# A change to a kernel

A Trainium2 kernel in raw Bass. Each change is traced through the code before it is run; then its result is given, and at the end why.

## The inputs

From the reference program:

~~~python
kernel_name = 'mk_metaformer_d1_conv_nchw384_r4_fc019b'
~~~

The reference program's inputs, by name, type and shape:

~~~text
x: float32 [1, 96, 48, 48]
L0_conv_w_qkv: float32 [288, 96]
L0_conv_b_qkv: float32 [288]
L0_conv_w_dw: float32 [288, 1, 3, 3]
L0_conv_b_dw: float32 [288]
L0_conv_w_proj: float32 [96, 96]
L0_conv_b_proj: float32 [96]
L0_conv_temperature: float32 [8, 1, 1]
L0_conv_a1: float32 [1]
L0_conv_a2: float32 [1]
L0_conv_a3: float32 [1]
L0_conv_a4: float32 [1]
L0_ffn_gate_w: float32 [96, 4]
L0_ffn_gate_b: float32 [4]
L0_ffn_w1: float32 [4, 96, 384]
L0_ffn_b1: float32 [4, 384]
L0_ffn_w2: float32 [4, 384, 96]
L0_ffn_b2: float32 [4, 96]
~~~

## The kernel

This version passes the check below. Parts that the changes do not touch are left out, as marked.

~~~python
import concourse.bass as bass
from concourse import mybir
from contextlib import ExitStack
F32 = mybir.dt.float32
F32R = mybir.dt.float32r
BF16 = mybir.dt.bfloat16
I32 = mybir.dt.int32
ALU = mybir.AluOpType
ACT = mybir.ActivationFunctionType
AX = mybir.AxisListType
C = 96
C1 = C + 1
IMG = 48
TOK = IMG * IMG
POOL = IMG // 2
PIX = POOL * POOL
PAD = POOL + 2
HEADS = 8
DH = C // HEADS
KEEP = (DH // 2, DH * 2 // 3, DH * 3 // 4, DH * 4 // 5)
CUTS = tuple(sorted(set(KEEP)))
NK = len(CUTS)
E = 4
HID = 4 * C
HT = HID // 128
NH = E * HT
BR = 5
BPX = BR * POOL
BLOCKS = (BPX,) * 4 + (PIX - 4 * BPX,)
NB = len(BLOCKS)
PH = 4
CH = PH * BPX
NT = NB * PH
NPAIR = NH // 2
LAG = 2
HB = 3
BANK = 512
HP = PIX // 2
TB = PIX // C
COLS = NB * CH
XW = C + E
P_QKV = 0
P_PROJ = P_QKV + 3 * C
P_PG = P_PROJ + C
P_PN = P_PG + E
P_GATE = P_PN + C1
P_DW = P_GATE + E
P_BDW = P_DW + 27
P_TEMP = P_BDW + 3
P_A = P_TEMP + 1
P_B2 = P_A + 4
P_END = P_B2 + E
K_ID = 0
K_BLK = K_ID + 128
K_THR = K_BLK + C
K_CEN = K_THR + DH * DH
K_GTHR = K_CEN + C
K_BG = K_GTHR + E * E
K_END = K_BG + E
S_RSQ = 0
S_NEG = S_RSQ + NT
S_EPS1 = S_NEG + NT
S_EPS2 = S_EPS1 + 1
S_END = S_EPS2 + NT
NORM_FLOOR = 1e-12
LN1_GROUPS = (0, PH, 2 * PH, NT)
XT_PIECES = (0, 4, 8, 14, NT)
Q, K, V = 0, 1, 2
QKV_ORDER = ((Q, 0), (K, 0), (V, 0), (Q, 1), (K, 1), (V, 1), (Q, 2), (Q, 3), (K, 2), (Q, 4), (K, 3), (K, 4),
             (V, 2), (V, 3), (V, 4))
QKV_BANKS = (0, 1, 2, 6, 7)
QK_TURNS = {Q: (1, 2), K: (0, 5)}
XG_CUTS = (0, 5, 8, 10, 11, 15, NT)
V_EARLY = 5
V_ROWS = (0, BR, POOL // 2)
WHOLE = (0, 1, 2, 3)
KEPT = 4
R_MAGIC = 1596536000.0
R_C0 = 1.6056
R_K = 0.375 ** 0.5
IDLE_START = 7
IDLE_TILES = 2
def projected(g, c):
    return QKV_ORDER.index((g, c)) + 1
def owner(k):
    return ((0, 1, 2, 0) if k < 3 * PH else (1, 1, 2, 2))[k % PH]
def owner2(k):
    return ((0, 1, 2, 0) if k < 2 * PH else (1, 2, 1, 2) if k < 3 * PH else (0, 1, 2, 2))[k % PH]
def owned(k, who, of):
    return sum(of(i) == who for i in range(k + 1))
def splits(n):
    return sum(i not in WHOLE for i in range(n + 1))
def finished(q):
    return tuple(e for e in range(E) if (HT * e + HT - 1) // 2 == q)
def build(nc, x, xt, par, b1, w1, w2, const, scratch, out):
    ctx = ExitStack()
    with ctx:
        def sb(name, shape, dt=F32):
            return ctx.enter_context(nc.sbuf_tensor(name, shape, dt))
        def sem(name):
            return ctx.enter_context(nc.semaphore(name))
        psum = ctx.enter_context(nc.psum_tensor("psum", [128, 8 * BANK], F32))
        def bank(b, rows=C, cols=BANK, at=0):
            return psum[0:rows, b * BANK + at:b * BANK + at + cols]
        xs = sb("xs", [C, COLS])
        pars = sb("pars", [C1, P_END])
        cst = sb("cst", [128, K_END])
        ident = cst[:, K_ID:K_ID + 128]
        steps = sb("steps", [128, S_END])
        idle_b = sb("idle_b", [128, BANK], BF16)
        w1s = sb("w1s", [C1, E * HID])
        w1_hi = sb("w1_hi", [C1, E * HID], F32R)
        w1_lo = sb("w1_lo", [C1, E * HID], F32R)
        w2s = sb("w2s", [128, NH * C])
        w2_hi = sb("w2_hi", [128, NH * C], F32R)
        w2_lo = sb("w2_lo", [128, NH * C], F32R)
        xte = sb("xte", [BPX, NT * C])
        x2t = sb("x2t", [BPX, NT * C])
        xnt = sb("xnt", [BPX, NT * C])
        g1 = sb("g1", [C, E])
        stats = sb("stats", [BPX, NT * 6])
        mv = sb("mv", [BPX, NT * 2])
        rs = {n: sb("rs_" + n, [BPX, NT]) for n in ("v", "nv", "s", "t", "u", "y", "z", "w", "r", "nmr")}
        xn = sb("xn", [C1, COLS])
        xn_hi = sb("xn_hi", [C1, COLS], F32R)
        xn_lo = sb("xn_lo", [C1, COLS], F32R)
        pooled = sb("pooled", [C, 3 * PAD * PAD])
        diag = sb("diag", [C, 18 * C])
        qkc = sb("qkc", [C, 2 * PIX])
        qkt = sb("qkt", [C, 2 * PIX])
        vc = sb("vc", [C, PIX])
        rqt = sb("rqt", [C, 1])
        warm = sb("warm", [C, 1])
        sqj = sb("sqj", [C, PIX])
        ssq = sb("ssq", [C, 3])
        norms = sb("norms", [C, 2])
        floored = sb("floored", [C, 2])
        rn = sb("rn", [C, 2])
        aw = sb("aw", [C, NK])
        rblk = sb("rblk", [C, C])
        sc_blk = sb("sc_blk", [C, C])
        sc = sb("sc", [C, DH])
        nmax = sb("nmax", [C, 1])
        ex = sb("ex", [C, DH])
        dif = sb("dif", [C, DH * DH])
        rank = sb("rank", [C, DH])
        kept = sb("kept", [C, NK * DH])
        ksum = sb("ksum", [C, NK])
        coef = sb("coef", [C, NK])
        scaled = sb("scaled", [C, NK * DH])
        att = sb("att", [C, C])
        weighed = sb("weighed", [C, NK * DH])
        att_t = sb("att_t", [C, C])
        go = sb("go", [C1, NB * BPX])
        pr = sb("pr", [C, PIX])
        gs = sb("gs", [BPX, NT * E])
        gm = sb("gm", [BPX, NT])
        gth = sb("gth", [BPX, NT * E])
        gnum = sb("gnum", [BPX, NT * E])
        gden = sb("gden", [BPX, NT * E])
        gex = sb("gex", [BPX, NT * E])
        gdif = sb("gdif", [BPX, NT * E * E])
        grank = sb("grank", [BPX, NT * E])
        gsum = sb("gsum", [BPX, 2 * NT])
        gate = sb("gate", [BPX, NT * E])
        gate_t = sb("gate_t", [NT * E, BPX])
        gb = sb("gb", [C, (NB - 1) * E * CH])
        hf = sb("hf", [128, HB * 2 * CH])
        h_hi = sb("h_hi", [128, HB * 2 * CH], F32R)
        h_lo = sb("h_lo", [128, HB * 2 * CH], F32R)
        y0 = pooled
        xt_in = [sem(f"xt_in{i}") for i in range(len(XT_PIECES) - 1)]
# ... lines 173 to 205 left out
        gb_in = [sem(f"gb_in{c}") for c in range(NB)]
        l1_done, gelu_done, h_split, l2_done = (sem(n) for n in ("l1_done", "gelu_done", "h_split", "l2_done"))
        last_l1, last_gelu, last_split = sem("last_l1"), sem("last_gelu"), sem("last_split")
        y0_done, kept_gated, y_gated = sem("y0_done"), sem("kept_gated"), sem("y_gated")
# ... lines 210 to 212 left out
        def padded(g):
            return pooled[:, g * PAD * PAD:(g + 1) * PAD * PAD].rearrange("p (a b) -> p a b", b=PAD)
        def tap(g, t, b):
            dy, dx = divmod(t, 3)
            r = b * POOL // 2 + dy
            return padded(g)[:, r:r + POOL // 2, dx:dx + POOL]
        def tap_all(g, t):
            dy, dx = divmod(t, 3)
            return padded(g)[:, dy:dy + POOL, dx:dx + POOL]
        def grid(ap):
            return ap.rearrange("p (a b) -> p a b", b=POOL)
        def half(ap, b, base=0):
            return ap[:, base + b * HP:base + (b + 1) * HP]
        def cols(ap, c, n=CH):
            return ap[:, c * n:(c + 1) * n]
        def phases(ap, c):
            return ap.rearrange("p (y n) -> p y n", y=PH)[:, :, 0:BLOCKS[c]]
        def block_of(ap, c):
            return phases(cols(ap, c), c)
        def out_of(b, c, rows=C):
            return phases(bank(b, rows, CH), c)
        def two_banks(b, c):
            return psum[:, b * BANK:(b + 2) * BANK].rearrange("p (j n) -> p j n", n=BANK)[:, :, 0:CH].rearrange(
                "p j (y n) -> p j y n", y=PH)[:, :, :, 0:BLOCKS[c]]
        def pair_of(ap, n):
            return cols(ap, n % HB, 2 * CH).rearrange("p (j y n) -> p j y n", j=2, y=PH)[:, :, :, 0:BLOCKS[n // NPAIR]]
        def by_tile(t, e=E):
            return t[:, :].rearrange("p (t e) -> p t e", e=e)
        def per_expert(t):
            return t.unsqueeze(2).broadcast_to([BPX, NT, E])
        def turn_bank(c):
            return (3, 5)[c % 2]
        def turn_bank2(c):
            return 6 + (c - 1) % 2 if c else 5
        def spread_gates(c):
            return cols(gb, c, E * CH) if c < NB - 1 else xn[0:C, 0:E * CH]
        def slot(g):
            return cols(qkt if g < KEPT else qkc, g % 2)
        def gates_of(c, e):
            return spread_gates(c).rearrange("p (y e n) -> p y e n", y=PH, e=E)[:, :, e, 0:BLOCKS[c]]
# ... lines 253 to 276 left out
        def _(pool):
            def diagonal(i, g, t):
                w = P_DW + 9 * g + t
                pool.tensor_scalar(diag[:, i * C:(i + 1) * C], ident[0:C, 0:C], pars[0:C, w:w + 1], None,
                                   ALU.mult).then_inc(diag_set, 1)
            def normalise(k, src, done):
                pool.tensor_scalar(xnt[:, k * C:(k + 1) * C], src[:, k * C:(k + 1) * C], rs["r"][:, k:k + 1],
                                   rs["nmr"][:, k:k + 1], ALU.mult, ALU.add).then_inc(done[2], 1)
            def w1_low(i):
                s = slice(i * HID, (i + 1) * HID)
                pool.wait_ge(w_hi, i + 1)
                pool.tensor_tensor(w1_lo[:, s], w1s[:, s], w1_hi[:, s].bitcast(F32), ALU.subtract).then_inc(w_lo, 1)
            pool.memset(xn[C:C1, 0:COLS // 2], 1.0).then_inc(xn_left, 1)
            pool.memset(pooled[:, :], 0.0).then_inc(border_set, 1)
# ... lines 291 to 318 left out
            for i in range(E):
                s = slice(i * HT * C, (i + 1) * HT * C)
                pool.tensor_tensor(w2_lo[:, s], w2s[:, s], w2_hi[:, s].bitcast(F32), ALU.subtract).then_inc(w_lo, 1)
            pool.wait_ge(ln2_rstd, 1)
            normalise(2, x2t, normed2)
# ... lines 324 to 328 left out
        def _(act):
# ... lines 330 to 333 left out
            def normalise(k, src, done):
                act.activation(xnt[:, k * C:(k + 1) * C], src[:, k * C:(k + 1) * C], ACT.Identity,
                               scale=rs["r"][:, k:k + 1], bias=rs["nmr"][:, k:k + 1]).then_inc(done[1], 1)
            def take(c):
                act.wait_ge(turned, c + 1)
                act.activation(block_of(xn, c)[0:C], out_of(turn_bank(c), c), ACT.Copy).then_inc(xn_ready, 1)
            def w1_high(i):
                s = slice(i * HID, (i + 1) * HID)
                act.activation(w1_hi[:, s], w1s[:, s], ACT.Copy).then_inc(w_hi, 1)
            def root1(i):
                z = slice(LN1_GROUPS[i], LN1_GROUPS[i + 1])
                act.wait_ge(ln1_var, z.stop)
                act.activation(rs["s"][:, z], mv[:, :].rearrange("p (t k) -> p t k", k=2)[:, z, 1], ACT.Sqrt,
                               bias=steps[0:BPX, S_EPS1:S_EPS1 + 1]).then_inc(ln1_root, 1)
# ... lines 348 to 374 left out
            def conv_bias(g):
                return pars[0:C, P_BDW + g:P_BDW + g + 1]
            def tap_weight(g, t):
                return pars[0:C, P_DW + 9 * g + t:P_DW + 9 * g + t + 1]
            def k_evict():
                act.wait_ge(kconv_done, 1)
                act.activation(half(qkc, 0, PIX), bank(3, cols=HP), ACT.Identity,
                               bias=conv_bias(K)).then_inc(k_ready, 1)
            def turn_copy(g, b, at):
                act.wait_ge(qkt_done, at)
                act.activation(half(qkt, b, g * PIX), bank(QK_TURNS[g][b], cols=HP), ACT.Copy).then_inc(qkt_copied, 1)
            def k_square(b):
                act.wait_ge(k_ready, b + 1)
                act.activation(half(sqj, b), half(qkc, b, PIX), ACT.Square, accum_out=ssq[:, 1 + b:2 + b]).then_inc(
                    k_squared, 1)
            act.wait_ge(pool_done, projected(Q, NB - 1))
            act.activation(grid(qkc[:, 0:PIX]), tap_all(Q, 0), ACT.Identity, scale=tap_weight(Q, 0),
                           bias=conv_bias(Q)).then_inc(q_first, 1)
            act.wait_ge(xn_left, 1)
            act.wait_ge(xn_right, 1)
            act.activation(xn_hi[C:C1, :], xn[C:C1, :], ACT.Copy).then_inc(hl_rows, 1)
            act.activation(xn_lo[C:C1, :], xn[C:C1, :], ACT.Copy, scale=0.0).then_inc(hl_rows, 1)
            act.wait_ge(w2_in, 16)
            act.activation(w2_hi[:, :], w2s[:, :], ACT.Copy).then_inc(w_hi, 1)
            k_evict()
            k_square(0)
            act.wait_ge(pool_done, projected(V, NB - 1))
            act.activation(grid(half(vc, 1)), tap(V, 0, 1), ACT.Identity, scale=tap_weight(V, 0),
                           bias=conv_bias(V)).then_inc(v_first, 1)
            act.wait_ge(q_tap, 8)
            act.wait_ge(k_squared, 1)
            act.activation(sqj[:, :], qkc[:, 0:PIX], ACT.Square, accum_out=ssq[:, 0:1]).then_inc(q_squared, 1)
            act.wait_ge(q_squared, 1)
            act.activation(norms[:, 0:1], ssq[:, 0:1], ACT.Sqrt).then_inc(q_root, 1)
            turn_copy(K, 0, 1)
            turn_copy(Q, 0, 2)
            turn_copy(Q, 1, 3)
            k_square(1)
            act.wait_ge(k_squared, 2)
            act.activation(norms[:, 1:2], ssq[:, 1:2], ACT.Sqrt, bias=ssq[:, 2:3]).then_inc(k_root, 1)
            act.wait_ge(warmed, 1)
            act.activation(warm[:, :], pars[0:C, P_TEMP:P_TEMP + 1], ACT.Exp, scale=0.0).then_inc(warmed, 1)
            act.wait_ge(nmax_done, 1)
            act.activation(ex[:, :], sc[:, :], ACT.Exp, bias=nmax[:, 0:1]).then_inc(exp_done, 1)
            act.wait_ge(warmed, 2)
            act.activation(warm[:, :], ssq[:, 0:1], ACT.Gelu)
            act.wait_ge(go_one, 1)
            def attended(b, i, j):
                act.wait_ge(av_done, b + 1)
                act.activation(go[0:C, i:j], bank((0, 2, 1)[b], cols=j - i), ACT.Gelu).then_inc(go_done, 1)
            def v_evict(i):
                act.wait_ge(vconv_done, i + 1)
                at, to = V_ROWS[i] * POOL, V_ROWS[i + 1] * POOL
                act.activation(vc[:, at:to], bank((7, 6)[i], cols=to - at), ACT.Identity, bias=conv_bias(V)).then_inc(
                    v_half, 1)
            v_evict(0)
            v_evict(1)
            attended(0, 0, BPX)
            attended(1, BPX, HP)
            attended(2, HP, PIX)
            def p_copy(b):
                act.wait_ge(proj_done, b + 1)
                act.activation(half(pr, b), bank((3, 6)[b], cols=HP), ACT.Copy).then_inc(proj_copied, 1)
            def take2(c):
                act.wait_ge(turned2, c + 1)
                act.activation(block_of(xn_hi, c)[0:C], out_of(turn_bank2(c), c), ACT.Copy).then_inc(xn2_hi, 1)
            def gelu(n):
                act.wait_ge(l1_done, n + 1)
                if n >= HB:
                    act.wait_ge(l2_done, 2 * (n - HB + 1))
                src = two_banks(n % 2 * 2, n // NPAIR)
                if n not in WHOLE:
                    act.activation(pair_of(h_hi, n), src, ACT.Gelu)
                act.activation(pair_of(hf, n), src, ACT.Gelu).then_inc(gelu_done, 1)
            def last_gelus(n):
                act.wait_ge(l2_done, 2 * (n - HB + 1))
                for j in range(2):
                    act.wait_ge(last_l1, j + 1)
                    src = two_banks(n % 2 * 2, n // NPAIR)[:, j]
                    act.activation(pair_of(h_hi, n)[:, j], src, ACT.Gelu)
                    act.activation(pair_of(hf, n)[:, j], src, ACT.Gelu).then_inc(last_gelu, 1)
            def keep(e):
                act.wait_ge(l2_done, HT * (e + 1))
                act.activation(cols(y0, e), bank(4 + e % 2, cols=CH), ACT.Identity,
                               bias=pars[0:C, P_B2 + e:P_B2 + e + 1]).then_inc(y0_done, 1)
            act.wait_ge(ln2_rstd, 1)
            normalise(1, x2t, normed2)
            take2(0)
            p_copy(0)
            p_copy(1)
            gelu(0)
            gelu(1)
            gelu(2)
            act.wait_ge(ln2_rstd, 2)
            for k in range(PH, NT):
                if owner2(k) == 1:
                    normalise(k, x2t, normed2)
            gelu(3)
            keep(0)
            act.wait_ge(gs_done, 1)
            act.activation(gth[:, :], gs[:, :], ACT.Tanh, scale=0.5).then_inc(tanh_done, 1)
            gelu(4)
            keep(1)
            take2(1)
            gelu(5)
            act.wait_ge(gate_turned, 1)
            act.activation(gate_t[:, :], bank(7, NT * E, BPX), ACT.Copy).then_inc(gate_copied, 1)
            gelu(6)
            keep(2)
            take2(2)
            gelu(7)
            keep(3)
            gelu(8)
            gelu(9)
            take2(3)
            gelu(10)
            gelu(11)
            take2(4)
            for n in range(12, NB * NPAIR - 1):
                gelu(n)
            last_gelus(NB * NPAIR - 1)
        @block.vector
        def _(dve):
            marks = [0]
            def mark(ins):
                marks[0] += 1
                ins.then_inc(dve_chain, 1)
                return marks[0]
            def need(n):
                dve.wait_ge(dve_chain, n)
            def rsqrt(b, z, rows, v, guard, op, done=None):
                at = {n: b[n][:, z] for n in b}
                n_cols = z.stop - z.start
                const = lambda of: steps[0:rows, of:of + n_cols]
                n = mark(dve.tensor_tensor(at["v"], v, const(guard), op))
                yield
                need(n)
                mark(dve.scalar_tensor_tensor(at["y"].bitcast(I32), at["v"].bitcast(I32), -0.5, const(S_RSQ), ALU.mult,
                                              ALU.add))
                n = mark(dve.tensor_tensor(at["nv"], at["v"], const(S_NEG), ALU.mult))
                yield
                need(n)
                n = mark(dve.tensor_tensor(at["s"], at["y"], at["y"], ALU.mult))
                yield
                need(n)
                n = mark(dve.tensor_tensor(at["t"], at["s"], at["nv"], ALU.mult))
                yield
                need(n)
                n = mark(dve.scalar_tensor_tensor(at["u"], at["t"], R_C0, at["t"], ALU.add, ALU.mult))
                mark(dve.scalar_tensor_tensor(at["s"], at["t"], R_C0, at["y"], ALU.add, ALU.mult))
                yield
                need(n)
                n = mark(dve.scalar_tensor_tensor(at["z"], at["t"], R_C0, at["u"], ALU.add, ALU.mult))
                yield
                need(n)
                n = mark(dve.scalar_tensor_tensor(at["w"], at["z"], 10 * R_K / 3, at["z"], ALU.add, ALU.mult))
                yield
                need(n)
                last = dve.scalar_tensor_tensor(at["r"], at["w"], 5 * R_K * R_K, at["s"], ALU.add, ALU.mult)
                if done:
                    last.then_inc(done, 1)
                    yield
                    dve.wait_ge(done, 1)
                else:
                    n = mark(last)
                    yield
                    need(n)
            def moments(z, which):
                return mv[:, :].rearrange("p (t k) -> p t k", k=2)[:, z, which]
            def less_mean(z, done):
                dve.scalar_tensor_tensor(rs["nmr"][:, z], moments(z, 0), -1.0, rs["r"][:, z], ALU.mult,
                                         ALU.mult).then_inc(done, 1)
            def stats1(k):
                if k in XT_PIECES:
                    dve.wait_ge(xt_in[XT_PIECES.index(k)], 16)
                dve.bn_stats(stats[:, k * 6:(k + 1) * 6], xte[:, k * C:(k + 1) * C]).then_inc(ln1_stats, 1)
            def moments1(k):
                dve.wait_ge(ln1_stats, k + 1)
                dve.bn_aggr(mv[:, 2 * k:2 * k + 2], stats[:, k * 6:(k + 1) * 6]).then_inc(ln1_var, 1)
            def normalise(k, src, done):
                dve.tensor_scalar(xnt[:, k * C:(k + 1) * C], src[:, k * C:(k + 1) * C], mv[:, 2 * k:2 * k + 1],
                                  rs["r"][:, k:k + 1], ALU.subtract, ALU.mult).then_inc(done[0], 1)
            dve.memset(idle_b[:, :].bitcast(F32), 0.0).then_inc(idle_set, 1)
            dve.memset(h_lo[:, 0:CH].bitcast(F32), 0.0).then_inc(idle_set, 1)
            dve.memset(steps[:, S_EPS1:S_EPS2], 1e-6).then_inc(eps_set, 1)
            for of, to, value in ((S_RSQ, S_NEG, R_MAGIC), (S_NEG, S_EPS1, -R_K), (S_EPS2, S_END, 1e-5)):
                mark(dve.memset(steps[:, of:to], value))
            dve.memset(xn[C:C1, COLS // 2:COLS], 1.0).then_inc(xn_right, 1)
            def group(i):
                return range(LN1_GROUPS[i], LN1_GROUPS[i + 1])
            def rstd1(i):
                z = slice(LN1_GROUPS[i], LN1_GROUPS[i + 1])
                dve.wait_ge(ln1_root, i + 1)
                need(mark(dve.reciprocal(rs["r"][:, z], rs["s"][:, z])))
                dve.wait_ge(ln1_var, z.stop)
                less_mean(z, ln1_rstd)
            def pool_block(n):
                g, c = QKV_ORDER[n]
                dve.wait_ge(qkv_done, n + 1)
                rows = BLOCKS[c] // POOL
                dve.tensor_reduce(padded(g)[:, 1 + BR * c:1 + BR * c + rows, 1:1 + POOL],
                                  out_of(QKV_BANKS[n % 5], c).rearrange("p y (a b) -> p a b y", b=POOL),
                                  AX.X, ALU.max).then_inc(pool_done, 1)
# ... lines 578 to 613 left out
            def v_add_tap(t):
                w = pars[0:C, P_DW + 9 * V + t:P_DW + 9 * V + t + 1]
                if t == 1:
                    dve.wait_ge(v_first, 1)
                    dve.wait_ge(pool_done, projected(V, NB - 1))
                else:
                    dve.wait_ge(v_tap, t - 1)
                o = grid(half(vc, 1))
                dve.scalar_tensor_tensor(o, tap(V, t, 1), w, o, ALU.mult, ALU.add).then_inc(v_tap, 1)
# ... lines 623 to 648 left out
            own = sc[:, :].unsqueeze(2).broadcast_to([C, DH, DH])
            need(mark(dve.tensor_tensor(sq3(dif[:, :]), other, own, ALU.subtract)))
            need(mark(dve.tensor_tensor(dif[:, :], dif[:, :], cst[0:C, K_THR:K_THR + DH * DH], ALU.is_gt)))
            need(mark(dve.tensor_reduce(rank[:, :], sq3(dif[:, :]), AX.X, ALU.add)))
            dve.wait_ge(exp_done, 1)
            for i, cut in enumerate(CUTS):
                n = mark(dve.scalar_tensor_tensor(kept[:, i * DH:(i + 1) * DH], rank[:, :], float(cut), ex[:, :],
                                                  ALU.is_lt, ALU.mult, accum_out=ksum[:, i:i + 1]))
            need(n)
            by_cut = lambda t: t[:, :].rearrange("p (k d) -> p k d", d=DH)
            over_cut = lambda t: t[:, :].unsqueeze(2).broadcast_to([C, NK, DH])
            dve.wait_ge(aw_set, 1)
            mark(dve.reciprocal(coef[:, :], ksum[:, :]))
            need(mark(dve.tensor_tensor(by_cut(weighed), by_cut(kept), over_cut(aw), ALU.mult)))
            need(mark(dve.tensor_tensor(by_cut(scaled), by_cut(weighed), over_cut(coef), ALU.mult)))
            dve.tensor_reduce(att[:, :].rearrange("p (h d) -> p h d", d=DH),
                              scaled[:, :].rearrange("p (k d) -> p d k", d=DH).unsqueeze(1).broadcast_to(
                                  [C, HEADS, DH, NK]), AX.X, ALU.add).then_inc(att_ready, 1)
            v_add_tap(V_EARLY + 1)
            dve.wait_ge(att_turned, 1)
            dve.tensor_tensor(att_t[:, :], bank(3, cols=C, at=128), blk, ALU.mult).then_inc(att_copied, 1)
            for t in range(V_EARLY + 2, 9):
                v_add_tap(t)
            def add_x(c):
                dve.wait_ge(x2p_done, 1 if c == 0 else 2)
                p = bank(7, BPX, C, at=c * XW).unsqueeze(1).broadcast_to([BPX, PH, C])
                dve.tensor_tensor(cols(x2t, c, PH * C).rearrange("p (y n) -> p y n", y=PH), p,
                                  cols(xte, c, PH * C).rearrange("p (y n) -> p y n", y=PH),
                                  ALU.add).then_inc(x2t_added, 1)
            def stats2(k):
                dve.wait_ge(x2t_added, k // PH + 1)
                dve.bn_stats(stats[:, k * 6:(k + 1) * 6], x2t[:, k * C:(k + 1) * C]).then_inc(ln2_stats, 1)
            def moments2(k):
                dve.wait_ge(ln2_stats, k + 1)
                return mark(dve.bn_aggr(mv[:, 2 * k:2 * k + 2], stats[:, k * 6:(k + 1) * 6]))
            def low2(c):
                dve.wait_ge(xn2_hi, c + 1)
                dve.tensor_tensor(block_of(xn_lo, c)[0:C], out_of(turn_bank2(c), c),
                                  block_of(xn_hi, c)[0:C].bitcast(F32), ALU.subtract).then_inc(xn2_lo, 1)
            add_x(0)
            for k in range(PH):
                stats2(k)
            for k in range(PH):
                n = moments2(k)
            need(n)
            chunk0, others = slice(0, PH), slice(PH, NT)
            for _ in rsqrt(rs, chunk0, BPX, moments(chunk0, 1), S_EPS2, ALU.add):
                pass
            less_mean(chunk0, ln2_rstd)
            for k in (0, 3):
                normalise(k, x2t, normed2)
            add_x(1)
            stats2(4)
            stats2(5)
            low2(0)
            xg = bank(4, BPX, NT * E).rearrange("p (c y e) -> p c y e", c=NB, y=PH)
            pg = bank(7, BPX, NB * XW).rearrange("p (c n) -> p c n", c=NB)[:, :, C:XW].unsqueeze(2).broadcast_to(
                [BPX, NB, PH, E])
            dve.wait_ge(xg_done, 1)
            gs4 = gs[:, :].rearrange("p (c y e) -> p c y e", c=NB, y=PH)
            gs_sum = mark(dve.tensor_copy(gs4, xg))
            add_x(2)
            add_x(3)
            add_x(4)
            need(gs_sum)
            dve.tensor_tensor(gs4, pg, gs4, ALU.add).then_inc(gs_read, 1)
            for k in range(6, NT):
                stats2(k)
            for k in range(PH, NT):
                n = moments2(k)
            need(n)
            for _ in rsqrt(rs, others, BPX, moments(others, 1), S_EPS2, ALU.add):
                pass
            less_mean(others, ln2_rstd)
            for k in range(PH, NT):
                if owner2(k) == 0:
                    normalise(k, x2t, normed2)
            dve.wait_ge(gs_read, 1)
            need(mark(dve.tensor_tensor(by_tile(gs), by_tile(gs), per_expert(rs["r"][:, :]), ALU.mult)))
            need(mark(dve.tensor_tensor(by_tile(gs), by_tile(gs), cst[0:BPX, K_BG:K_BG + E].unsqueeze(1).broadcast_to(
                [BPX, NT, E]), ALU.add)))
            need(mark(dve.tensor_reduce(gm[:, :], by_tile(gs), AX.X, ALU.max)))
            dve.tensor_tensor(by_tile(gs), by_tile(gs), per_expert(gm[:, :]), ALU.subtract).then_inc(gs_done, 1)
            dve.wait_ge(gs_done, 1)
            g4 = gdif[:, :].rearrange("p (t i j) -> p t i j", i=E, j=E)
            g_other = by_tile(gs).unsqueeze(2).broadcast_to([BPX, NT, E, E])
            g_own = by_tile(gs).unsqueeze(3).broadcast_to([BPX, NT, E, E])
            n = mark(dve.tensor_tensor(g4, g_other, g_own, ALU.subtract))
            need(n)
            thr = cst[0:BPX, K_GTHR:K_GTHR + E * E].unsqueeze(1).broadcast_to([BPX, NT, E * E])
            by_pair = gdif[:, :].rearrange("p (t k) -> p t k", k=E * E)
            n = mark(dve.tensor_tensor(by_pair, by_pair, thr, ALU.is_gt))
            need(n)
            n = mark(dve.tensor_reduce(grank[:, :], g4, AX.X, ALU.add))
            dve.wait_ge(tanh_done, 1)
            n = mark(dve.tensor_scalar(gden[:, :], gth[:, :], -1.0, 1.0, ALU.mult, ALU.add))
            mark(dve.tensor_scalar(gnum[:, :], gth[:, :], 1.0, None, ALU.add))
            need(n)
            need(mark(dve.reciprocal(gden[:, :], gden[:, :])))
            need(mark(dve.tensor_tensor(gex[:, :], gnum[:, :], gden[:, :], ALU.mult)))
            mark(dve.tensor_reduce(gm[:, :], by_tile(gex), AX.X, ALU.add))
            need(mark(dve.scalar_tensor_tensor(gate[:, :], grank[:, :], 2.0, gex[:, :], ALU.is_lt, ALU.mult)))
            need(mark(dve.tensor_reduce(gsum[:, 0:NT], by_tile(gate), AX.X, ALU.add)))
            need(mark(dve.scalar_tensor_tensor(gsum[:, NT:], gm[:, :], 1e-9, gsum[:, 0:NT], ALU.mult, ALU.add)))
            need(mark(dve.reciprocal(gm[:, :], gsum[:, NT:])))
            dve.tensor_tensor(by_tile(gate), by_tile(gate), per_expert(gm[:, :]), ALU.mult).then_inc(gate_done, 1)
            def add_residual(c):
                p = pr[:, c * BPX:c * BPX + BLOCKS[c]].unsqueeze(1).broadcast_to([C, PH, BLOCKS[c]])
                dve.tensor_tensor(block_of(xs, c), block_of(xs, c), p, ALU.add).then_inc(acc[c], 1)
            def split(n):
                if n in WHOLE:
                    return
                dve.wait_ge(gelu_done, n + 1)
                dve.tensor_tensor(pair_of(h_lo, n), pair_of(hf, n), pair_of(h_hi, n).bitcast(F32),
                                  ALU.subtract).then_inc(h_split, 1)
            def last_splits(n):
                for j in range(2):
                    dve.wait_ge(last_gelu, j + 1)
                    dve.tensor_tensor(pair_of(h_lo, n)[:, j], pair_of(hf, n)[:, j],
                                      pair_of(h_hi, n)[:, j].bitcast(F32), ALU.subtract).then_inc(last_split, 1)
            def weigh(c, e):
                dve.wait_ge(gb_in[c], 16)
                g = c * E + e
                if g < KEPT:
                    dve.wait_ge(y0_done, g + 1)
                    dve.tensor_tensor(phases(slot(g), c), phases(cols(y0, g), c), gates_of(c, e),
                                      ALU.mult).then_inc(kept_gated, 1)
                else:
                    dve.wait_ge(l2_done, c * NH + (e + 1) * HT)
                    dve.scalar_tensor_tensor(phases(slot(g), c), out_of(4 + e % 2, c), pars[0:C, P_B2 + e:P_B2 + e + 1],
                                             gates_of(c, e), ALU.add, ALU.mult).then_inc(y_gated, 1)
            def add_expert(c, e):
                g = c * E + e
                if g < KEPT:
                    dve.wait_ge(kept_gated, g + 1)
                else:
                    dve.wait_ge(y_gated, g - KEPT + 1)
                dve.wait_ge(acc[c], e + 1)
                dve.tensor_tensor(block_of(xs, c), block_of(xs, c), phases(slot(g), c), ALU.add).then_inc(acc[c], 1)
            low2(1)
            split(4)
            split(5)
            dve.wait_ge(x_in, 16)
            dve.wait_ge(xg_done, 1)
            dve.wait_ge(proj_copied, 2)
            for c in range(2):
                add_residual(c)
            last = NB * NPAIR - 1
            for n in range(NPAIR, last + 1):
                c, p = divmod(n, NPAIR)
                if n == last:
                    last_splits(n)
                else:
                    split(n)
                if n == 6:
                    low2(2)
                    add_residual(2)
                if n == 7:
                    add_residual(3)
                    add_residual(4)
                if n == 9:
                    low2(3)
                if n == 11:
                    low2(4)
                d, q = divmod(n - LAG, NPAIR)
                for e in finished(q) if d else ():
                    weigh(d, e)
                if 9 <= n <= 12:
                    weigh(0, n - 9)
                for e in finished(q) if d else ():
                    add_expert(d, e)
                if 9 <= n <= 12:
                    add_expert(0, n - 9)
            for q in range(NPAIR - LAG, NPAIR):
                for e in finished(q):
                    weigh(NB - 1, e)
                    add_expert(NB - 1, e)
        @block.tensor
        def _(pe):
            def idle(n, b):
                for _ in range(n):
                    pe.matmul(bank(b, 128), idle_b[:, 0:128], idle_b[:, :], start=True, stop=True)
            def idle_tiles(n):
                zeros = h_lo.bitcast(F32)
                for _ in range(n):
                    for j in range(4):
                        for i in range(3):
                            rows = slice(32 * i, 32 * i + 32)
                            pe.matmul(psum[32 * j:32 * j + 32, i * BANK:i * BANK + HP], zeros[rows, 0:32],
                                      zeros[rows, 0:HP], start=True, stop=True)
            def three(o, w_h, w_l, m_h, m_l, start=True, stop=True, low=None):
                pe.matmul(o, w_h, m_h, start=start, stop=False)
                pe.matmul(o, w_l, m_h, start=False, stop=False)
                if low:
                    pe.wait_ge(*low)
                return pe.matmul(o, w_h, m_l, start=False, stop=stop)
            def turn(c):
                if c >= 2:
                    pe.wait_ge(xn_ready, c - 1)
                n = BLOCKS[c]
                for y in range(PH):
                    k = c * PH + y
                    pe.wait_ge(normed[owner(k)], owned(k, owner(k), owner))
                    ins = pe.transpose(bank(turn_bank(c), cols=n, at=y * BPX), xnt[0:n, k * C:(k + 1) * C],
                                       ident[0:n, 0:n])
                ins.then_inc(turned, 1)
            def x_scores(i):
                for k in range(XG_CUTS[i], XG_CUTS[i + 1]):
                    ins = pe.matmul(bank(4, BPX, E, at=k * E), xs[:, k * BPX:(k + 1) * BPX], g1[:, :], start=True,
                                    stop=True)
                return ins
            def k_convolve(b, a, z):
                if a == 0 and b == 0:
                    pe.wait_ge(xn_ready, NB)
                    pe.wait_ge(pool_done, projected(K, 2))
                elif a == 0:
                    pe.wait_ge(pool_done, projected(K, NB - 1))
                for t in range(a, z):
                    pe.wait_ge(diag_set, t + 1)
                    ins = pe.matmul(bank((3, 5)[b], cols=HP), diag[:, t * C:(t + 1) * C], tap(K, t, b),
                                    start=(t == 0), stop=(t == 8))
                if z == 9:
                    ins.then_inc(kconv_done, 1)
            def v_convolve(i, a, z):
                at, to = V_ROWS[i], V_ROWS[i + 1]
                if a == 0:
                    pe.wait_ge(pool_done, projected(V, NB - 1))
                for t in range(a, z):
                    dy, dx = divmod(t, 3)
                    pe.wait_ge(diag_set, 9 + t + 1)
                    ins = pe.matmul(bank((7, 6)[i], cols=(to - at) * POOL), diag[:, (9 + t) * C:(10 + t) * C],
                                    padded(V)[:, at + dy:to + dy, dx:dx + POOL], start=(t == 0), stop=(t == 8))
                if z == 9:
                    ins.then_inc(vconv_done, 1)
            def project_qkv(n):
                g, c = QKV_ORDER[n]
                pe.wait_ge(xn_ready, c + 1)
                if n >= 5:
                    pe.wait_ge(pool_done, n - 4)
                pe.matmul(out_of(QKV_BANKS[n % 5], c), pars[0:C1, P_QKV + g * C:P_QKV + (g + 1) * C], block_of(xn, c),
                          start=True, stop=True).then_inc(qkv_done, 1)
# ... lines 890 to 923 left out
            def turn_pixels(g, b):
                for t in range(TB // 2):
                    at = g * PIX + b * HP + t * C
                    ins = pe.transpose(bank(QK_TURNS[g][b], cols=C, at=t * C), qkc[:, at:at + C], ident[0:C, 0:C])
                ins.then_inc(qkt_done, 1)
            def scores(j):
                return pe.matmul(bank(3, cols=C), qkt[:, j * C:(j + 1) * C], qkt[:, PIX + j * C:PIX + (j + 1) * C],
                                 start=(j == 0), stop=(j == TB - 1))
# ... lines 932 to 964 left out
            def project(c):
                return pe.matmul(bank(7, BPX, XW, at=c * XW), go[:, c * BPX:(c + 1) * BPX], pars[:, P_PROJ:P_PROJ + XW],
                                 start=True, stop=True)
            def turn2(c):
                if c == 1:
                    pe.wait_ge(proj_copied, 2)
                if c == 2:
                    pe.wait_ge(gate_copied, 1)
                if c >= 3:
                    pe.wait_ge(xn2_lo, c - 1)
                n = BLOCKS[c]
                for y in range(PH):
                    k = c * PH + y
                    pe.wait_ge(normed2[owner2(k)], owned(k, owner2(k), owner2))
                    ins = pe.transpose(bank(turn_bank2(c), cols=n, at=y * BPX), xnt[0:n, k * C:(k + 1) * C],
                                       ident[0:n, 0:n])
                ins.then_inc(turned2, 1)
            pe.wait_ge(go_done, 1)
            project(0).then_inc(x2p_done, 1)
            x_scores(3)
            pe.wait_ge(v_tap, 8)
            pe.matmul(bank(1, cols=HP), att_t[:, :], half(vc, 1), start=True, stop=True).then_inc(av_done, 1)
            x_scores(4)
            idle(2, 5)
            pe.wait_ge(go_done, 3)
            pe.wait_ge(att_copied, 1)
            pe.wait_ge(spread_done, 1)
            for b in range(2):
                pe.matmul(bank((3, 6)[b], cols=HP), pars[:, P_PROJ:P_PROJ + C], half(go, b), start=True,
                          stop=True).then_inc(proj_done, 1)
            pe.wait_ge(x2t_added, 1)
            for c in range(1, NB):
                ins = project(c)
            ins.then_inc(x2p_done, 1)
            idle(2, 5)
            turn2(0)
            x_scores(5).then_inc(xg_done, 1)
            def first(n):
                c, p = divmod(n, NPAIR)
                if n == 1:
                    pe.wait_ge(proj_copied, 1)
                if n >= 2:
                    pe.wait_ge(gelu_done, n - 1)
                if p == 0:
                    pe.wait_ge(xn2_hi, c + 1)
                for j in (2 * p, 2 * p + 1):
                    w = slice(j * 128, (j + 1) * 128)
                    ins = three(out_of(2 * (n % 2) + j % 2, c, 128), w1_hi[:, w], w1_lo[:, w], block_of(xn_hi, c),
                                block_of(xn_lo, c), low=(xn2_lo, c + 1) if j == 0 else None)
                    if n == NB * NPAIR - 1:
                        ins.then_inc(last_l1, 1)
                if n < NB * NPAIR - 1:
                    ins.then_inc(l1_done, 1)
            def output_free(g):
                if g == 0:
                    pe.wait_ge(gs_read, 1)
                if g < 2:
                    return
                if g - 2 < KEPT:
                    pe.wait_ge(y0_done, g - 1)
                else:
                    pe.wait_ge(y_gated, g - 2 - KEPT + 1)
            def second(n):
                c, p = divmod(n, NPAIR)
                if n in WHOLE:
                    pe.wait_ge(gelu_done, n + 1)
                elif n < NB * NPAIR - 1:
                    pe.wait_ge(w_lo, 2 * E)
                    pe.wait_ge(h_split, splits(n))
                for j in (2 * p, 2 * p + 1):
                    e, t = divmod(j, HT)
                    if n == NB * NPAIR - 1:
                        pe.wait_ge(last_split, j - 2 * p + 1)
                    if t == 0:
                        output_free(c * E + e)
                    o = out_of(4 + e % 2, c)
                    w = slice(j * C, (j + 1) * C)
                    if n in WHOLE:
                        ins = pe.matmul(o, w2s[:, w], pair_of(hf, n)[:, j % 2], start=(t == 0), stop=(t == HT - 1))
                    else:
                        ins = three(o, w2_hi[:, w], w2_lo[:, w], pair_of(h_hi, n)[:, j % 2], pair_of(h_lo, n)[:, j % 2],
                                    start=(t == 0), stop=(t == HT - 1))
                    ins.then_inc(l2_done, 1)
            pe.wait_ge(w_lo, E)
            pe.wait_ge(w2_in, 16)
            pe.wait_ge(hl_rows, 2)
            for n in range(NB * NPAIR):
                first(n)
                if n >= LAG:
                    second(n - LAG)
                if n == 4:
                    turn2(1)
                if n == 5:
                    pe.wait_ge(gate_done, 1)
                    pe.transpose(bank(7, NT * E, BPX), gate[:, :], ident[0:BPX, 0:BPX]).then_inc(gate_turned, 1)
                if n == 6:
                    turn2(2)
                if n == 9:
                    turn2(3)
                if n == 11:
                    turn2(4)
            for n in range(NB * NPAIR - LAG, NB * NPAIR):
                second(n)
def _constants(gate_b):
    import numpy as np
    k = np.zeros((128, K_END), np.float32)
    k[:, K_ID:K_ID + 128] = np.eye(128)
    k[:C, K_BLK:K_BLK + C] = np.kron(np.eye(HEADS), np.ones((DH, DH)))
    k[:, K_THR:K_THR + DH * DH] = np.tril(np.full((DH, DH), -1e-37), -1).reshape(-1)
    k[:C, K_CEN:K_CEN + C] = np.eye(C) - 1.0 / C
    k[:, K_GTHR:K_GTHR + E * E] = np.tril(np.full((E, E), -1e-37), -1).reshape(-1)
    k[:, K_BG:K_BG + E] = gate_b
    return k
def kernel(x, L0_conv_w_qkv, L0_conv_b_qkv, L0_conv_w_dw, L0_conv_b_dw, L0_conv_w_proj, L0_conv_b_proj,
           L0_conv_temperature, L0_conv_a1, L0_conv_a2, L0_conv_a3, L0_conv_a4,
           L0_ffn_gate_w, L0_ffn_gate_b, L0_ffn_w1, L0_ffn_b1, L0_ffn_w2, L0_ffn_b2):
    import numpy as np
    import concourse.bacc as bacc
    from concourse import mybir as mb
    from concourse.bass_utils import run_bass_kernel_spmd as run
    f = lambda a: np.ascontiguousarray(np.asarray(a))
    par = np.zeros((C1, P_END), np.float32)
    par[:C, P_QKV:P_QKV + 3 * C] = f(L0_conv_w_qkv).T
    par[C, P_QKV:P_QKV + 3 * C] = f(L0_conv_b_qkv)
    par[:C, P_PROJ:P_PROJ + C] = f(L0_conv_w_proj).T
    par[C, P_PROJ:P_PROJ + C] = f(L0_conv_b_proj)
    par[:C, P_PN:P_PN + C] = f(L0_conv_w_proj)
    par[:C, P_PN + C] = f(L0_conv_b_proj)
    par[:C, P_GATE:P_GATE + E] = f(L0_ffn_gate_w)
    par[:C, P_DW:P_DW + 27] = f(L0_conv_w_dw).reshape(3, C, 9).transpose(1, 0, 2).reshape(C, 27)
    par[:C, P_BDW:P_BDW + 3] = f(L0_conv_b_dw).reshape(3, C).T
    par[:C, P_TEMP] = np.repeat(f(L0_conv_temperature).reshape(-1), DH)
    for i, a in enumerate((L0_conv_a1, L0_conv_a2, L0_conv_a3, L0_conv_a4)):
        par[:C, P_A + i] = f(a)[0]
    par[:C, P_B2:P_B2 + E] = f(L0_ffn_b2).T
    xp = np.zeros((C, PH, NB * BPX), np.float32)
    xp[:, :, :PIX] = f(x).reshape(C, POOL, 2, POOL, 2).transpose(0, 2, 4, 1, 3).reshape(C, PH, PIX)
    xp = f(xp.reshape(C, PH, NB, BPX).transpose(0, 2, 1, 3))
    xt = f(xp.transpose(3, 1, 2, 0))
    arrays = {
        "x": xp.reshape(C, COLS),
        "xt": xt.reshape(BPX, NT * C),
        "par": par,
        "b1": f(L0_ffn_b1).reshape(1, E * HID),
        "w1": f(L0_ffn_w1),
        "w2": f(L0_ffn_w2),
        "consts": _constants(f(L0_ffn_gate_b)),
    }
    nc = bacc.Bacc("TRN2", target_bir_lowering=False, num_devices=1)
    args = [nc.dram_tensor(n, a.shape, mb.dt.float32, kind="ExternalInput").ap() for n, a in arrays.items()]
    scratch = nc.dram_tensor("gates", (NT * E, BPX), mb.dt.float32, kind="Internal").ap()
    out = nc.dram_tensor("out", (C, COLS), mb.dt.float32, kind="ExternalOutput").ap()
    build(nc, *args, scratch, out)
    r = run(nc, [arrays], core_ids=[0])
    y = r.results[0]["out"].reshape(C, NB, PH, BPX).transpose(0, 2, 1, 3).reshape(C, PH, NB * BPX)[:, :, :PIX]
    y = y.reshape(C, 2, 2, POOL, POOL).transpose(0, 3, 1, 4, 2)
    return f(y).reshape(1, C, IMG, IMG)
~~~

## The check

Each version is built for the chip and then run in the instruction-level simulator with its race detector on. The run must end, and the outputs must be finite and agree with the reference within bounds. A version can fail by a data race, a semaphore race, a deadlock, NaN or inf, wrong values, a read of memory that it has not written, or a refusal by the build. The simulator fills memory that was never written with NaN and refuses most reads of bytes that still belong to an earlier tile. The race detector takes semaphore waits and drains, with what follows from them, as order. Queue order serves between TensorE's matmuls and transposes, except in the row-tile case below; on another engine it does not order a compute instruction's write after an earlier compute instruction's read, whatever the distance. It also counts as data races, when nothing orders them, two engines on one PSUM bank and 32-partition quadrant, reads included; two matmuls from different row tiles of one tiling mode into one bank and quadrant; and two Pool instructions in which different Q7 cores both read or both write the same 16 partitions, the cores being counted from each operand's start partition. A wait on an engine's compute instruction covers its earlier compute instructions. Most reads of SBUF or PSUM bytes last written under another tensor's name are refused, padding included.

## Change 1, to the kernel above

~~~diff
--- before.py
+++ after.py
@@ -73,7 +73,7 @@
 XG_CUTS = (0, 5, 8, 10, 11, 15, NT)
 V_EARLY = 5
 V_ROWS = (0, BR, POOL // 2)
-WHOLE = (0, 1, 2, 3)
+WHOLE = (0, 1, 2)
 KEPT = 4
 R_MAGIC = 1596536000.0
 R_C0 = 1.6056
@@ -470,16 +470,16 @@
                 if owner2(k) == 1:
                     normalise(k, x2t, normed2)
             gelu(3)
-            keep(0)
             act.wait_ge(gs_done, 1)
             act.activation(gth[:, :], gs[:, :], ACT.Tanh, scale=0.5).then_inc(tanh_done, 1)
+            take2(1)
             gelu(4)
+            keep(0)
             keep(1)
-            take2(1)
             gelu(5)
+            gelu(6)
             act.wait_ge(gate_turned, 1)
             act.activation(gate_t[:, :], bank(7, NT * E, BPX), ACT.Copy).then_inc(gate_copied, 1)
-            gelu(6)
             keep(2)
             take2(2)
             gelu(7)
@@ -740,12 +740,21 @@
             n = mark(dve.tensor_tensor(by_pair, by_pair, thr, ALU.is_gt))
             need(n)
             n = mark(dve.tensor_reduce(grank[:, :], g4, AX.X, ALU.add))
+            def split(n):
+                if n in WHOLE:
+                    return
+                dve.wait_ge(gelu_done, n + 1)
+                dve.tensor_tensor(pair_of(h_lo, n), pair_of(hf, n), pair_of(h_hi, n).bitcast(F32),
+                                  ALU.subtract).then_inc(h_split, 1)
+            split(3)
+            low2(1)
             dve.wait_ge(tanh_done, 1)
             n = mark(dve.tensor_scalar(gden[:, :], gth[:, :], -1.0, 1.0, ALU.mult, ALU.add))
             mark(dve.tensor_scalar(gnum[:, :], gth[:, :], 1.0, None, ALU.add))
             need(n)
             need(mark(dve.reciprocal(gden[:, :], gden[:, :])))
             need(mark(dve.tensor_tensor(gex[:, :], gnum[:, :], gden[:, :], ALU.mult)))
+            split(4)
             mark(dve.tensor_reduce(gm[:, :], by_tile(gex), AX.X, ALU.add))
             need(mark(dve.scalar_tensor_tensor(gate[:, :], grank[:, :], 2.0, gex[:, :], ALU.is_lt, ALU.mult)))
             need(mark(dve.tensor_reduce(gsum[:, 0:NT], by_tile(gate), AX.X, ALU.add)))
@@ -755,12 +764,6 @@
             def add_residual(c):
                 p = pr[:, c * BPX:c * BPX + BLOCKS[c]].unsqueeze(1).broadcast_to([C, PH, BLOCKS[c]])
                 dve.tensor_tensor(block_of(xs, c), block_of(xs, c), p, ALU.add).then_inc(acc[c], 1)
-            def split(n):
-                if n in WHOLE:
-                    return
-                dve.wait_ge(gelu_done, n + 1)
-                dve.tensor_tensor(pair_of(h_lo, n), pair_of(hf, n), pair_of(h_hi, n).bitcast(F32),
-                                  ALU.subtract).then_inc(h_split, 1)
             def last_splits(n):
                 for j in range(2):
                     dve.wait_ge(last_gelu, j + 1)
@@ -785,8 +788,6 @@
                     dve.wait_ge(y_gated, g - KEPT + 1)
                 dve.wait_ge(acc[c], e + 1)
                 dve.tensor_tensor(block_of(xs, c), block_of(xs, c), phases(slot(g), c), ALU.add).then_inc(acc[c], 1)
-            low2(1)
-            split(4)
             split(5)
             dve.wait_ge(x_in, 16)
             dve.wait_ge(xg_done, 1)
@@ -1054,7 +1055,7 @@
                     second(n - LAG)
                 if n == 4:
                     turn2(1)
-                if n == 5:
+                if n == 6:
                     pe.wait_ge(gate_done, 1)
                     pe.transpose(bank(7, NT * E, BPX), gate[:, :], ident[0:BPX, 0:BPX]).then_inc(gate_turned, 1)
                 if n == 6:
~~~

### Trace

1. Hunks in order.
 - `WHOLE` becomes (0, 1, 2). Pair 3 now uses `h_hi`, `h_lo`, `w2_hi`, `w2_lo`, and `splits` shifts by one.
 - ACT: `keep(0)` moves after `gelu(4)`, `take2(1)` before it, and `gelu(6)` before the `gate_turned` wait.
 - DVE: `split` is defined earlier. `split(3)` and `low2(1)` run before the `tanh_done` wait, and `split(4)` runs after `gex`. The old `low2(1)`/`split(4)` calls go.
 - PE: the gate transpose into bank 7 moves from n == 5 to n == 6.

2. Constants: HT = 3, NH = 12, NPAIR = 6, NB = 5, CH = 480, HB = 3. Pair 3 is chunk 0, hidden tiles 6 and 7, expert 2, slot 0. `splits(3)` = 1, `splits(4)` = 2, `splits(5)` = 3. DVE issues splits 3, 4, 5, then 6 onward from the loop, so each count matches its pair and none is skipped or doubled.

3. Is slot 0 of `h_lo` free for `split(3)`? `idle_tiles` reads `h_lo` columns 0 to 287 as zeros. Its call is in lines left out, but no call appears in the printed PE tail. `split(3)` waits `gelu_done` >= 4. `gelu(3)` waited `l1_done` >= 4, set by `first(3)`, and a wait on a PE instruction covers its earlier ones. The zero memset is older still, on the same chain. `split(4)` uses slot 1, which has no earlier reader.

4. Who fills the operands of `second(3)`? `gelu(3)` now writes `h_hi` and `hf` slot 0, since 3 is not in `WHOLE`. It waits `l2_done` >= 2, so `second(0)` has finished with `hf` slot 0. `second(3)` waits `w_lo` >= 8 and `h_split` >= 1. Pool raises the last `w_lo` after reading `w2_hi`. Pool's wait for `w2_hi` lies in omitted lines, which the diff leaves alone. The F32R operands are written by ACT copy, ACT Gelu and subtractions into F32R tensors.

5. Reuse of slot 0: `gelu(6)` waits `l2_done` >= 8, which is `second(3)` complete, and that waited on `split(3)`. Both readers of `hf` and `h_hi` are therefore finished. `split(6)` waits `gelu_done` >= 7, so PE's read of `h_lo` slot 0 is covered too.

6. Can `take2(1)` stall ACT before `gelu(4)`? It needs `turned2` >= 2, from `turn2(1)` at n == 4. PE first runs `first(4)` (`gelu_done` >= 3) and `second(2)` (`gelu_done` >= 3), then waits `proj_copied` >= 2 and the `normed2` counts. ACT's share precedes `gelu(3)`, and DVE's precedes `gs_done`. Pool's normalisations for later chunks are in omitted lines, but they gate on `ln2_rstd`. No dependency on `gelu(4)` exists.

7. DVE side: `split(3)` needs `gelu(3)`, which needs `second(0)`, which needs `gs_read`; DVE signalled that earlier. `low2(1)` needs `take2(1)`, behind `gs_done`, already signalled. `split(4)` needs `gelu(4)`: `l1_done` 5 and `l2_done` 4, both reached without DVE's gate work. No cycle arises.

8. Does the late `keep(0)` hold PE? At n = 5, `second(3)` calls `output_free(2)`, needing `y0_done` >= 1. ACT reaches `keep(0)` after `gelu(4)`, and `l2_done` 3 exists. At n = 6, `second(4)` needs `y0_done` >= 2; `keep(1)` needs `l2_done` 6, supplied by `second(2)`. Both resolve.

9. Gate path: `gelu(6)` needs `first(6)`, which waits `gelu_done` 5, `xn2_hi` 2 and `xn2_lo` 2, all available. After `second(4)`, PE waits `gate_done` and transposes into bank 7. ACT copies it and raises `gate_copied`, and only then does `turn2(2)` write bank 7. The transpose statement precedes `turn2(2)` in the same iteration. `keep(2)` needs `l2_done` 9 against 10 present. `gelu(7)` needs `first(7)` and `l2_done` 10; `second(5)` needs `split(5)`, after `gelu(5)`. A middle trip holds: `gelu(12)` needs `l2_done` 20, from `second(9)` at n = 11.

10. PSUM banks: `first(5)` overwrites banks 2 and 3 after `gelu_done` 4. `low2(1)` reads bank 6 after ACT's `take2(1)`, through `xn2_hi` >= 2. The next write there, `turn2(3)`, waits `xn2_lo` 2. ACT's keeps read banks 4 and 5, reused only behind `y0_done`. The Trainium skill's PSUM page makes cross-engine same bank and quadrant access an error; each of these pairs is separated by a semaphore.

11. DVE chain: `def split(n)` has a local n. The outer n is reassigned at `gden` before `need(n)`. `gnum` is covered by the later wait on the reciprocal. `gex` is waited on before `split(4)`, so the following reduction remains safe. The VectorE page warns that same-engine read-after-write needs a semaphore, and none is lost here.

12. Values: pair 3 uses the three-product split already used for later pairs, and experts 0 and 1 stay whole. Gate selection uses separate scores, so no rank changes. The last pair, 29, keeps its own path; `second(28)` waits `splits(28)` = 26, the total through pair 28.

13. No fault was found. The riskiest new access is `split(3)` writing the zero region of `h_lo`, closed by `dve.wait_ge(gelu_done, n + 1)` through `l1_done`. The reordered ACT queue has no cycle in the printed lines. The forecast is a pass.

Verdict before the run: it passes the check (chance of passing: 92 in 100).

### Result

The version passed the check. It also gave the right result on a Trainium2 chip.

## Why change 1 passed

A near version read memory that it had not written, or went out of bounds:

~~~text
RuntimeError: Attempt to read data for sbuf tensor h_lo (id: 79) accessed memory that's uninitialized
~~~

From that version to this one (the hunks that bear on the fault; 3 others are left out):

~~~diff
--- before.py
+++ after.py
@@ -741,4 +741,12 @@
             need(n)
             n = mark(dve.tensor_reduce(grank[:, :], g4, AX.X, ALU.add))
+            def split(n):
+                if n in WHOLE:
+                    return
+                dve.wait_ge(gelu_done, n + 1)
+                dve.tensor_tensor(pair_of(h_lo, n), pair_of(hf, n), pair_of(h_hi, n).bitcast(F32),
+                                  ALU.subtract).then_inc(h_split, 1)
+            split(3)
+            low2(1)
             dve.wait_ge(tanh_done, 1)
             n = mark(dve.tensor_scalar(gden[:, :], gth[:, :], -1.0, 1.0, ALU.mult, ALU.add))
@@ -756,10 +765,4 @@
                 p = pr[:, c * BPX:c * BPX + BLOCKS[c]].unsqueeze(1).broadcast_to([C, PH, BLOCKS[c]])
                 dve.tensor_tensor(block_of(xs, c), block_of(xs, c), p, ALU.add).then_inc(acc[c], 1)
-            def split(n):
-                if n in WHOLE:
-                    return
-                dve.wait_ge(gelu_done, n + 1)
-                dve.tensor_tensor(pair_of(h_lo, n), pair_of(hf, n), pair_of(h_hi, n).bitcast(F32),
-                                  ALU.subtract).then_inc(h_split, 1)
             def last_splits(n):
                 for j in range(2):
@@ -786,6 +789,4 @@
                 dve.wait_ge(acc[c], e + 1)
                 dve.tensor_tensor(block_of(xs, c), block_of(xs, c), phases(slot(g), c), ALU.add).then_inc(acc[c], 1)
-            low2(1)
-            split(4)
             split(5)
             dve.wait_ge(x_in, 16)
~~~

Raising pair 3 out of `WHOLE` makes `second(3)` read `pair_of(h_lo, 3)`, columns 0 to 959 of slot 0. Before `split(3)`, the printed code writes only columns 0 to 479 there, with the zero memset for the idle tiles. This version adds `split(3)`, so the whole slot is filled before `pe.wait_ge(h_split, splits(n))`, which asks for 1, lets PE read it.

The near version has the new `WHOLE` but calls only `split(4)` and `split(5)` before the loop. A count does not say which split raised it: `split(4)` fills slot 1 and brings `h_split` to 1. PE is then let into slot 0. Hidden tile 6 would meet zeros there, and tile 7's columns 480 to 959 were never written. The message names `h_lo` and uninitialized memory; that tile 7 is the reader is likely, since the message does not name the instruction. The deciding rules come from the code's counts and from the message.

Moving the gate transpose to n == 6 stays safe because it still precedes `turn2(2)`, which waits `gate_copied` before it writes bank 7. The reuse of slot 0 is closed by `act.wait_ge(l2_done, 2 * (n - HB + 1))`, 8 for `gelu(6)`.

The trace in hindsight. The forecast was right. Step 2 decided it: splits 3, 4, 5 and onward match `splits(3)` = 1, `splits(4)` = 2, `splits(5)` = 3, and step 12's 26 for pair 28 recounts as pairs 3 to 28. Step 13 called `split(3)` a write into the zero region, but neither it nor step 3 said that this write is also the only printed one of columns 480 to 959 before PE reads them, the point that the near run shows. Steps 3, 4 and 6 rested partly on left-out lines: the call of `idle_tiles`, Pool's wait for `w2_hi`, and Pool's normalisations. The simulator's pass settles those doubts for the checker, and the separate chip run gave the right result.

To carry over. When one more pair joins a path guarded by a counting semaphore, check that its own producer is issued and fills the exact slot read, because a later pair's increment can meet the same count.
